# Radial MLP of the edge stream: first two layers as 64x64 PE tiles sharing both z_ps banks, odd partial sums moved to z_ps bank 1, waits and step order rearranged

A Trainium2 kernel in raw Bass, reviewed for correctness before it was run.

## The reference

~~~python
import numpy as np
import jax
import jax.numpy as jnp
def _softmax(x, axis=-1):
    return jax.nn.softmax(x, axis=axis)
def _gelu(x):
    return jax.nn.gelu(x, approximate=True)
def _silu(x):
    return jax.nn.silu(x)
def _sigmoid(x):
    return jax.nn.sigmoid(x)
def _layernorm(x, axis=-1, eps=1e-05):
    m = jnp.mean(x, axis=axis, keepdims=True)
    v = jnp.var(x, axis=axis, keepdims=True)
    return (x - m) / jnp.sqrt(v + eps)
def _scatter_add(tgt, idx, src, axis=0):
    return tgt.at[idx].add(src)
def _segment_sum(src, seg, n):
    return jax.ops.segment_sum(src, seg, n)
kernel_name = 'mk_gnn_preln_d1_gnn_r8_884bc8'
def setup_inputs(seed: int=0):
    np.random.seed(seed)
    _w = jnp.asarray
    def _rec_inputs():
        import jax
        import jax.numpy as jnp
        _gk = jax.random.key(seed)
        x = -0.000202 + 1 * jax.random.normal(jax.random.fold_in(_gk, 1), (12500, 128), jnp.float32)
        src = jax.random.randint(jax.random.fold_in(_gk, 2), (400000,), 0, 12500, jnp.int32)
        dst = jnp.minimum((12500 * jax.random.uniform(jax.random.fold_in(_gk, 3), (400000,)) ** 2.0).astype(jnp.int32), 99999)
        _o = jnp.argsort(dst, stable=True)
        src = src[_o]
        dst = dst[_o]
        edge_attr_32 = 0.000196303 + 1.00016 * jax.random.normal(jax.random.fold_in(_gk, 13), (400000, 32), jnp.float32)
        edge_weight1 = jax.random.uniform(jax.random.fold_in(_gk, 14), (400000, 1), jnp.float32, 0.0, 1)
        node_vec1 = jax.random.uniform(jax.random.fold_in(_gk, 15), (12500, 1), jnp.float32, 0.0, 1)
        return (x, src, dst, edge_attr_32, edge_weight1, node_vec1)
    x, src, dst, edge_attr_32, edge_weight1, node_vec1 = _rec_inputs()
    def _L0_gnn_setup():
        import jax, jax.numpy as jnp
        import numpy as np
        N, E = (6250, 100000)
        C, A_ALL, RAD_IN, FC1, FC2 = (128, 256, 32, 64, 64)
        H, AH, VH = (8, 16, 16)
        def _radial_mlp(x, w1, b1, w2, b2, w3, b3):
            x = jax.nn.silu(x @ w1 + b1)
            x = jax.nn.silu(x @ w2 + b2)
            return x @ w3 + b3
        def _smooth_leaky_relu(x, a=0.2):
            return 0.5 * (1.0 + a) * x + 0.5 * (1.0 - a) * x * (2.0 * jax.nn.sigmoid(x) - 1.0)
        def _segment_softmax(scores, seg, num_segments):
            m = jax.ops.segment_max(scores, seg, num_segments=num_segments)
            m = jnp.where(jnp.isfinite(m), m, 0.0)
            e = jnp.exp(scores - m[seg])
            s = jax.ops.segment_sum(e, seg, num_segments=num_segments)
            return e / (s[seg] + 1e-16)
        key = jax.random.key(seed)
        ks = jax.random.split(key, 16)
        def g(k, shape):
            scale = 1.0 / np.sqrt(shape[0])
            return jax.random.normal(k, shape, dtype=jnp.float32) * scale
        return {'node_input': jax.random.normal(ks[0], (N, C), dtype=jnp.float32), 'node_attr': jnp.ones((N, 1), jnp.float32), 'edge_attr': jax.random.uniform(ks[1], (E, 1), dtype=jnp.float32), 'edge_scalars': jax.random.normal(ks[2], (E, RAD_IN), dtype=jnp.float32), 'edge_src': jax.random.randint(ks[3], (E,), 0, N, dtype=jnp.int32), 'edge_dst': jax.random.randint(ks[4], (E,), 0, N, dtype=jnp.int32), 'batch': jnp.zeros((N,), jnp.int32), 'w_src': g(ks[5], (C, C)), 'b_src': jnp.zeros((C,), jnp.float32), 'w_dst': g(ks[6], (C, C)), 'fc_w1': g(ks[7], (RAD_IN, FC1)), 'fc_b1': jnp.zeros((FC1,), jnp.float32), 'fc_w2': g(ks[8], (FC1, FC2)), 'fc_b2': jnp.zeros((FC2,), jnp.float32), 'fc_w3': g(ks[9], (FC2, C)), 'fc_b3': jnp.zeros((C,), jnp.float32), 'w_sep': g(ks[10], (C, A_ALL)), 'b_sep': jnp.zeros((A_ALL,), jnp.float32), 'alpha_dot': jax.random.normal(ks[11], (1, H, AH), dtype=jnp.float32) * np.sqrt(2.0 / (H * AH)), 'w_proj': g(ks[12], (H * VH, C)), 'b_proj': jnp.zeros((C,), jnp.float32)}
    _L0_gnn_all = _L0_gnn_setup()
    _L0_gnn_in = {k: v for k, v in _L0_gnn_all.items() if k in ('w_src', 'b_src', 'w_dst', 'fc_w1', 'fc_b1', 'fc_w2', 'fc_b2', 'fc_w3', 'fc_b3', 'w_sep', 'b_sep', 'alpha_dot', 'w_proj', 'b_proj')}
    del _L0_gnn_all
    return {'x': x, 'src': src, 'dst': dst, 'edge_attr_32': edge_attr_32, 'edge_weight1': edge_weight1, 'node_vec1': node_vec1, 'L0_gnn_w_src': _L0_gnn_in['w_src'], 'L0_gnn_b_src': _L0_gnn_in['b_src'], 'L0_gnn_w_dst': _L0_gnn_in['w_dst'], 'L0_gnn_fc_w1': _L0_gnn_in['fc_w1'], 'L0_gnn_fc_b1': _L0_gnn_in['fc_b1'], 'L0_gnn_fc_w2': _L0_gnn_in['fc_w2'], 'L0_gnn_fc_b2': _L0_gnn_in['fc_b2'], 'L0_gnn_fc_w3': _L0_gnn_in['fc_w3'], 'L0_gnn_fc_b3': _L0_gnn_in['fc_b3'], 'L0_gnn_w_sep': _L0_gnn_in['w_sep'], 'L0_gnn_b_sep': _L0_gnn_in['b_sep'], 'L0_gnn_alpha_dot': _L0_gnn_in['alpha_dot'], 'L0_gnn_w_proj': _L0_gnn_in['w_proj'], 'L0_gnn_b_proj': _L0_gnn_in['b_proj']}
def reference(x, src, dst, edge_attr_32, edge_weight1, node_vec1, L0_gnn_w_src, L0_gnn_b_src, L0_gnn_w_dst, L0_gnn_fc_w1, L0_gnn_fc_b1, L0_gnn_fc_w2, L0_gnn_fc_b2, L0_gnn_fc_w3, L0_gnn_fc_b3, L0_gnn_w_sep, L0_gnn_b_sep, L0_gnn_alpha_dot, L0_gnn_w_proj, L0_gnn_b_proj):
    import jax
    import jax.numpy as jnp
    def _L0_gnn_ref(node_input, node_attr, edge_attr, edge_scalars, edge_src, edge_dst, batch, w_src, b_src, w_dst, fc_w1, fc_b1, fc_w2, fc_b2, fc_w3, fc_b3, w_sep, b_sep, alpha_dot, w_proj, b_proj):
        import jax, jax.numpy as jnp
        import numpy as np
        N, E = (6250, 100000)
        C, A_ALL, RAD_IN, FC1, FC2 = (128, 256, 32, 64, 64)
        H, AH, VH = (8, 16, 16)
        def _radial_mlp(x, w1, b1, w2, b2, w3, b3):
            x = jax.nn.silu(x @ w1 + b1)
            x = jax.nn.silu(x @ w2 + b2)
            return x @ w3 + b3
        def _smooth_leaky_relu(x, a=0.2):
            return 0.5 * (1.0 + a) * x + 0.5 * (1.0 - a) * x * (2.0 * jax.nn.sigmoid(x) - 1.0)
        def _segment_softmax(scores, seg, num_segments):
            m = jax.ops.segment_max(scores, seg, num_segments=num_segments)
            m = jnp.where(jnp.isfinite(m), m, 0.0)
            e = jnp.exp(scores - m[seg])
            s = jax.ops.segment_sum(e, seg, num_segments=num_segments)
            return e / (s[seg] + 1e-16)
        n_nodes = node_input.shape[0]
        n_edges = edge_src.shape[0]
        msg_src = node_input @ w_src + b_src
        msg_dst = node_input @ w_dst
        message = msg_src[edge_src] + msg_dst[edge_dst]
        rad_w = _radial_mlp(edge_scalars, fc_w1, fc_b1, fc_w2, fc_b2, fc_w3, fc_b3)
        message = message * edge_attr * rad_w
        message = message @ w_sep + b_sep
        msg_h = message.reshape(n_edges, H, AH + VH)
        alpha = _smooth_leaky_relu(msg_h[:, :, :AH])
        value = msg_h[:, :, AH:]
        score = jnp.einsum('ehk,ahk->eh', alpha, alpha_dot)
        att = _segment_softmax(score, edge_dst, n_nodes)[..., None]
        out = jax.ops.segment_sum(value * att, edge_dst, num_segments=n_nodes)
        out = out.reshape(n_nodes, H * VH)
        return out @ w_proj + b_proj
    batch0 = jnp.zeros((12500,), jnp.int32)
    h = jnp.maximum(_layernorm(x, axis=-1), 0.0)
    x = x + _L0_gnn_ref(h, node_vec1, edge_weight1, edge_attr_32, src, dst, batch0, L0_gnn_w_src, L0_gnn_b_src, L0_gnn_w_dst, L0_gnn_fc_w1, L0_gnn_fc_b1, L0_gnn_fc_w2, L0_gnn_fc_b2, L0_gnn_fc_w3, L0_gnn_fc_b3, L0_gnn_w_sep, L0_gnn_b_sep, L0_gnn_alpha_dot, L0_gnn_w_proj, L0_gnn_b_proj)
    return x
_drawn_inputs = setup_inputs
def setup_inputs(seed=0):
    import zlib
    import numpy as np
    out = dict(_drawn_inputs(seed))
    spreads = {'L0_gnn_b_src': (0.0, 0.8),
     'L0_gnn_fc_b1': (0.0, 0.8),
     'L0_gnn_fc_b2': (0.0, 0.304),
     'L0_gnn_fc_b3': (0.0, 0.1),
     'L0_gnn_b_sep': (0.0, 0.1),
     'L0_gnn_b_proj': (0.0, 0.1)}
    factors = {'L0_gnn_alpha_dot': 8.0}
    for name, (base, spread) in spreads.items():
        noise = np.random.default_rng([zlib.crc32(name.encode()), seed]).standard_normal(out[name].shape)
        drawn = base * np.exp(spread * noise) if base else spread * noise
        out[name] = jnp.asarray(drawn.astype(out[name].dtype))
    for name, factor in factors.items():
        out[name] = (out[name] * factor).astype(out[name].dtype)
    return out
~~~

## The kernel before

This version passed the check below.

Parts that the change does not touch are left out, as marked.

~~~python
import concourse.bass as bass
from concourse import mybir
from contextlib import ExitStack
P = 128
N, E, C = 12500, 400000, 128
RAD, FC = 32, 64
H, AH = 8, 16
NB = -(-N // P)
CE = 2 * P
REL_W = CE // 2
ROW_W = REL_W + CE
TE = 2 * CE
SUB = TE // P
NT = -(-E // CE)
G = 16
LAG = 30
NI = -(-(NT + NB - 1) // (2 * G)) * 2 * G
NTILE = NI // 2
NG = NTILE // G
TPAD = NI - NB + 1
EPAD = TPAD * CE
NK = NI // P
STEP = 2 ** (G - 1)
RW = 4
RSRC, RDST, REA = 0, 1, 2
HV = AH + 1
AW = H * HV
EC = E // P
BIG = 1e30
PARTS = 2
FAR = -1e6
SS = 5
NS = E // (SS * P)
NQ = -(-EPAD // TE)
# ... lines 35 to 51 left out
def gnn_kernel(nc, x, src, dst, edge_attr, edge_weight, w_src, b_src, w_dst, fc_w1, fc_b1, fc_w2, fc_b2,
               fc_w3, fc_b3, w_sep, b_sep, alpha_dot, w_proj, b_proj, attr_t, out):
    f32, i32, bf16, f32r = mybir.dt.float32, mybir.dt.int32, mybir.dt.bfloat16, mybir.dt.float32r
    ALU = mybir.AluOpType
    ACT = mybir.ActivationFunctionType
    ctx = ExitStack()
    def sb(name, shape, dt=f32):
        return ctx.enter_context(nc.sbuf_tensor(name, shape, dt))
    def dram(name, shape, dt=f32):
        return nc.dram_tensor(name, shape, dt, kind="Internal").ap()
# ... lines 62 to 83 left out
    with ctx:
# ... lines 85 to 110 left out
        z_ps = ctx.enter_context(nc.psum_tensor("z_ps", [P, 2, 512], f32))
        xT_ps = ctx.enter_context(nc.psum_tensor("xT_ps", [P, 512], f32))
        a_ps = ctx.enter_context(nc.psum_tensor("a_ps", [P, 512], f32))
        v_ps = ctx.enter_context(nc.psum_tensor("v_ps", [P, 512], f32))
        sc_ps = ctx.enter_context(nc.psum_tensor("sc_ps", [P, 512], f32))
        rad_ps = ctx.enter_context(nc.psum_tensor("rad_ps", [P, 2, 512], f32))
        PS = [z_ps[:, 0]] + [v[:, :] for v in (xT_ps, a_ps, v_ps, sc_ps)] + [z_ps[:, 1], rad_ps[:, 0], rad_ps[:, 1]]
        node_stage = ctx.enter_context(ExitStack())
        xs = node_stage.enter_context(nc.sbuf_tensor("xs", [P, NB, C], f32))
        wnode = node_stage.enter_context(nc.sbuf_tensor("wnode", [P, 2 * C], f32))
        bsrc = node_stage.enter_context(nc.sbuf_tensor("bsrc", [P, C], f32))
        XA, XZ = 32, 64
        s_x = [node_stage.enter_context(nc.semaphore(f"x_in{n}")) for n in range(3)]
        s_w = node_stage.enter_context(nc.semaphore("node_weights_in"))
        dst_next = node_stage.enter_context(nc.sbuf_tensor("dst_next", [P, EC + 1], f32))
        far = node_stage.enter_context(nc.sbuf_tensor("far", [1, EPAD - E], f32))
        zeros = node_stage.enter_context(nc.sbuf_tensor("zeros", [1, EPAD - E], f32))
        firsts = node_stage.enter_context(nc.sbuf_tensor("firsts", [1, NT - 1], f32))
        s_est = node_stage.enter_context(nc.semaphore("edges_stored"))
        tail = N - (NB - 1) * P
        with ExitStack() as part, nc.Block() as block:
            def tb(name, shape, dt=f32):
                return part.enter_context(nc.sbuf_tensor(name, shape, dt))
            def ts(name):
                return part.enter_context(nc.semaphore(name))
# ... lines 136 to 205 left out
        with ExitStack() as part, nc.Block() as block:
            def tb(name, shape, dt=f32):
                return part.enter_context(nc.sbuf_tensor(name, shape, dt))
            def ts(name):
                return part.enter_context(nc.semaphore(name))
# ... lines 211 to 243 left out
            def _(sp):
                flag = sp.value_load(unsorted[0:1, 0:1], min_val=0, max_val=1)
                with sp.If(flag == 1):
                    sp.wait_ge(s_est, 96)
                    for n, moving, n_digit, n_ops, free, loaded, vec, prod, (scat, go) in loops:
                        with sp.Fori(0, NS) as t:
# ... lines 250 to 254 left out
                            else:
                                sp.dma_start(keys[:, :, :], subtiles(records_by_low)[bass.ds(t, 1)].rearrange("o p s f -> p (o s) f")).then_inc(loaded, 16)
                            if moving:
                                rows = subtiles(edge_attr if n == 0 else attrs_by_low)
                                sp.dma_start(moved[:, :, :], rows[bass.ds(t, 1)].rearrange("o p s f -> p (o s) f")).then_inc(loaded, 16)
                    sp.wait_ge(s_c2, 2)
                    sp.dma_start(attrs[E:NQ * TE, :].rearrange("(p j) f -> p (j f)", p=P), no_rows[:, :]).then_inc(s_ain, 16)
                    sp.wait_ge(s_ain, 16)
                    sp.wait_ge(s_sorted, 1)
                    with sp.Fori(0, NQ) as t:
# ... lines 265 to 267 left out
                        sp.wait_ge(s_aTs, t + 1)
                        sp.dma_start(attr_t_sorted[bass.ds(2 * t, 2)].rearrange("c f e -> (c f) e"), rows_t[:, :]).then_inc(s_ast, 16)
                    sp.dma_start(firsts[:, :], dst_s[1:NT, 0:1].rearrange("t a -> a t"),
                                 allow_slow_non_contiguous=True).then_inc(s_est, 16)
# ... lines 272 to 304 left out
            def _(dve):
                flag = dve.value_load(unsorted[0:1, 0:1], min_val=0, max_val=1)
                with dve.If(flag == 1):
# ... lines 308 to 313 left out
                    for n, moving, n_digit, n_ops, free, loaded, vec, prod, (scat, go) in loops:
# ... lines 315 to 323 left out
                        with dve.Fori(0, NS) as t:
                            dve.wait_ge(loaded, (t + 1) * 16 * ((3 if n == 0 else 1) + int(moving)))
                            for s in range(SS):
                                def done(ins, k):
# ... lines 328 to 368 left out
        with ExitStack() as part, nc.Block() as block:
            def tb(name, shape, dt=f32):
                return part.enter_context(nc.sbuf_tensor(name, shape, dt))
            def ts(name):
                return part.enter_context(nc.semaphore(name))
            S = 7
# ... lines 375 to 435 left out
            RS, CI = 10, 7
# ... lines 437 to 444 left out
            def _(sp):
# ... lines 446 to 467 left out
                def store_rows(k):
                    u = k % 2
                    rows = slice(P * k, P * (k + 1))
                    sp.wait_ge(s_eg[u], 16 * (k // 2 + 1))
                    sp.dma_start(edge_rows[rows, REL_W:ROW_W], ea_g[:, u]).then_inc(s_out[u], 16)
                    sp.wait_ge(s_row, RS * (k + 1))
                    sp.dma_start(pen_rows[rows, :], pen[:, u]).then_inc(s_out[u], 16)
                    sp.dma_start(mask_rows[rows, :], mask[:, u]).then_inc(s_out[u], 16)
                    sp.dma_start(edge_rows[rows, 0:REL_W], rel_b[:, u].bitcast(f32)).then_inc(s_out[u], 16)
                    sp.wait_ge(s_idxd, 2 * k + 1)
                    sp.dma_start(idx_rows[8 * k:8 * (k + 1)].rearrange("g p c -> p g c"),
# ... lines 479 to 500 left out
            def _(pool):
# ... lines 502 to 505 left out
                def gather_rows(k):
# ... lines 507 to 515 left out
                    pool.indirect_dma_start(drow[:, u, 0:1], None, flat(dst_s).rearrange("(e a) -> e a", a=1),
                                            bass.IndirectOffsetOnAxis(ap=prev_c[:, k:k + 1], axis=0)).then_inc(s_dg[u], 16)
                    pool.indirect_dma_start(src_g[:, u], None, src_s, at).then_inc(s_sg[u], 16)
                    pool.indirect_dma_start(ea_g[:, u], None, ea_s, at).then_inc(s_eg[u], 16)
# ... lines 520 to 522 left out
            def _(dve):
# ... lines 524 to 570 left out
                dve.memset(table[:, :, NI:NI + 2], 0.0)
                dve.tensor_tensor(keep[:, 1:NI], blocks[:, 1:NI], blocks[:, 0:NI - 1], ALU.is_equal).then_inc(s_word, 1)
                dve.memset(keep[:, 0:1], 0.0)
                dve.tensor_copy(moves[:, :, 0], blocks[0:1, :].rearrange("o (w i) -> o w i", i=G)[:, :, 0]).then_inc(s_word, 1)
# ... lines 575 to 596 left out
                def steering(n):
                    if n == 0:
                        dve.wait_ge(s_word, 3)
                        dve.tensor_scalar(moves[:, :, 1:G], keep[0:1, :].rearrange("o (w i) -> o w i", i=G)[:, :, 1:G], -1.0, 1.0, ALU.mult, ALU.add).then_inc(s_word, 1)
                    elif n == 1:
                        dve.wait_ge(s_word, 4)
# ... lines 603 to 679 left out
                def by_group(v):
                    return v.rearrange("o (g n) -> o g n", n=G)
                dve.tensor_tensor(rows_b, by_group(inner[:, :, 0]), by_group(first[:, :, 1]), ALU.add).then_inc(s_pens, 1)
                dve.wait_ge(s_pens, 1)
                dve.tensor_tensor(rows_b, rows_b, by_group(inner[:, :, 1]), ALU.add).then_inc(s_pens, 1)
                dve.wait_ge(s_pens, 2)
                dve.tensor_tensor(rows_f, rows_b, by_group(first[:, :, 0]), ALU.add).then_inc(s_pens, 1)
                dve.wait_ge(s_pens, 3)
                dve.tensor_tensor(rows_b, rows_b, by_group(after[:, :, 0]), ALU.add).then_inc(s_pens, 1)
            @block.scalar
            def _(act):
# ... lines 691 to 695 left out
                def norm(b):
                    need(act, s_hT, b - 1)
                    act.activation(h[:, b % 2, :], xs[:, b, :], ACT.Relu, bias=shift[:, b:b + 1], scale=rstd[:, b:b + 1]).then_inc(s_h, 1)
                def copy_hT(b):
                    act.wait_ge(s_hT, b + 1)
# ... lines 701 to 721 left out
            def _(pe):
# ... lines 723 to 737 left out
                def transpose(b):
                    pe.wait_ge(s_h, b + 1)
                    need(pe, s_hTs, b - 1)
                    pe.transpose(PS[b % 2][:, 0:C], h[:, b % 2, :], ident[:, :]).then_inc(s_hT, 1)
                def product(b):
                    pe.wait_ge(s_hTs, b + 1)
                    if b == 0:
# ... lines 745 to 779 left out
        with ExitStack() as part, nc.Block() as block:
            def tb(name, shape, dt=f32):
                return part.enter_context(nc.sbuf_tensor(name, shape, dt))
            def ts(name):
                return part.enter_context(nc.semaphore(name))
            U, R, V = 4, 4, 32
            KS = 21
            AHEAD = U - 1
            UA = 8
            AHEAD_A = UA - 1
            NPAIR = NTILE // 2
            X1, X2, XF = 2 * AW, 2 * AW + 32, 2 * AW + 64
            attr = tb("attr", [P, UA, P])
            win = tb("win", [P, U, 2, PARTS, C], f32r)
            rows_bc = tb("rows_bc", [P, 2, 4, ROW_W])
            idx = tb("idx", [P, 2, 2 * G], i32)
            gath = tb("gath", [P, U, SUB, C])
            hotT = tb("hotT", [P, 4, TE], f32r)
            h1 = tb("h1", [P, 2, 2, P])
            h2 = tb("h2", [P, 2 * CE])
            apart = tb("apart", [P, 4, CE])
            row_below = tb("row_below", [P, 1])
            spare = tb("spare", [P, 1])
            rads = tb("rads", [P, 4, TE])
            msgT = tb("msgT", [P, 2, TE])
            sil = tb("sil", [P, 8, TE])
            vals = tb("vals", [P, V, SUB, H, HV])
            hot = tb("hot", [P, 4, SUB, P])
            wval = tb("wval", [P, 4, SUB, H, HV])
            run = tb("run", [P, R, 2, AW])
            rescaled = tb("rescaled", [P, AW])
            mask = tb("mask_g", [P, TE], bf16)
            pen = tb("pen_g", [P, TE + 2], bf16)
# ... lines 813 to 840 left out
            s_apart = ts("places_apart")
            def there(t):
                return not isinstance(t, int) or 0 <= t < NTILE
            def group(n):
                return not isinstance(n, int) or 0 <= n < NG
            def later(g, j, d):
                return g + (j + d) // G, (j + d) % G
            def edges(v):
# ... lines 849 to 853 left out
            def _(sp):
# ... lines 855 to 873 left out
                def load_attr(g, j, attr_v):
# ... lines 875 to 880 left out
                    for i, (c, b) in enumerate(items):
                        sp.dma_start(attr[rows, 2 * (u // 2) + i], attr_v[bass.ds(c, 1)].rearrange("o f e -> (o f) e")).then_inc(s_attr[u // 2], 16)
                    to_come[t] = [b for c, b in items]
                def load(g, j):
# ... lines 885 to 888 left out
                    for i, b in enumerate(to_come.pop(t)):
                        sp.dma_start(win[:, u, i].rearrange("p n c -> p (n c)").bitcast(f32),
                                     msg_dst[bass.ds(b, 1)].rearrange("o p c -> p (o c)")).then_inc(s_rows[k % 2], 16)
                    if t % 2 == 0:
                        need(sp, s_rads, k - 1)
                        sp.dma_start(rows_bc[:, k % 2].rearrange("p i w -> p (i w)"),
                                     edge_rows.rearrange("(k i) w -> k (i w)", i=4)[bass.ds(k, 1), :].broadcast_to((P, 4 * ROW_W))).then_inc(s_rows[k % 2], 16)
                def load_masks(n):
                    need(sp, s_soft, KS * n - 1)
                    for a in range(4):
                        rows = slice(32 * a, 32 * (a + 1))
                        sp.dma_start(mask[rows, :],
                                     mask_by_row[bass.ds(n, 1), a].rearrange("o q e -> (o q) e").unsqueeze(1).broadcast_to((4, H, TE))).then_inc(s_pm, 16)
                        sp.dma_start(pen[rows, 0:TE + 1],
                                     pen_by_row[bass.ds(n, 1), a].rearrange("o q e -> (o q) e").unsqueeze(1).broadcast_to((4, H, TE + 1))).then_inc(s_pm, 16)
                    sp.dma_start(row_pen[:, :], row_pens[bass.ds(n, 1), :].broadcast_to((H, 2 * G))).then_inc(s_pm, 16)
                    sp.dma_start(rel_first[:, :], per_item[2:3, :].rearrange("o (n i) -> (o n) i", i=2 * G)[bass.ds(n, 1), 0:1].broadcast_to((H, 1)),
                                 allow_slow_non_contiguous=True).then_inc(s_pm, 16)
                def store(g, j):
                    k = (G * g + j) // 2
                    sp.wait_ge(s_run, 4 * k + 4)
                    sp.dma_start(sums[bass.ds(4 * k, 4)].rearrange("i p c -> p i c"),
                                 run[:, 2 * (k % 2):2 * (k % 2) + 2].rearrange("p n i c -> p (n i) c")).then_inc(s_rst[k % 2], 16)
                def stepper(attr_v):
                    def step(g, j):
# ... lines 914 to 918 left out
                        if there(t) and j == 1:
                            if not (isinstance(g, int) and g == 0):
                                sp.wait_ge(s_gath[U - 1], 64 * U * g)
                                sp.dma_start(idx[:, 1], idx_rows[bass.ds(2 * g + 1, 1)].rearrange("o p c -> p (o c)")).then_inc(s_idx[1], 16)
                        if there(t) and j == 9 and group(g + 1):
                            sp.wait_ge(s_gath[U - 1], 64 * U * g + 128)
                            sp.dma_start(idx[:, 0], idx_rows[bass.ds(2 * g + 2, 1)].rearrange("o p c -> p (o c)")).then_inc(s_idx[0], 16)
                        if group(g) and j == 14:
                            load_masks(g)
# ... lines 928 to 941 left out
                for r in range(2):
                    sp.wait_ge(s_rst[r], 16 * (NPAIR // 2))
            @block.gpsimd
            def _(pool):
                def gather(g, j):
# ... lines 947 to 952 left out
                    for s in range(SUB):
                        at = SUB * (j % 8) + s
                        pool.indirect_dma_start(gath[:, u, s], None, msg_src,
                                                bass.IndirectOffsetOnAxis(ap=idx[:, j // 8, at:at + 1], axis=0)).then_inc(s_gath[u], 16)
                stream(pool, gather, NG)
            @block.vector
            def _(dve):
                def soft(n, j):
# ... lines 961 to 977 left out
                    elif j == 6:
                        dve.wait_ge(s_x1, n + 1)
                        dve.tensor_copy(ends_h[:, :], rad_ps[0:H, 1, X1:X1 + 2 * G]).then_inc(s_soft, 1)
                        dve.wait_ge(s_soft, k + 7)
                        dve.tensor_tensor_scan(carry[:, 1:G + 1], row_pen[:, 0:G], ends_h[:, 0:G], carry[:, 0:1], ALU.add, ALU.max).then_inc(s_soft, 1)
# ... lines 983 to 997 left out
                    elif j == 10:
# ... lines 999 to 1002 left out
                        dve.tensor_tensor(shifted[:, :], shifted[:, :], fwd[:, :], ALU.subtract).then_inc(s_soft, 1)
                    elif j == 12:
                        dve.wait_ge(s_exp, n + 1)
                        dve.tensor_scalar(drop[:, :], drop[:, :], -1.0, None, ALU.add).then_inc(s_soft, 1)
                        dve.tensor_scalar(drop_hot[:, :], iota_row[0:H, :], rel_first[:, :], None, ALU.is_equal).then_inc(s_soft, 1)
                        dve.wait_ge(s_soft, k + 18)
                        dve.tensor_scalar(drop_w[:, :], ident[0:H, 0:H], drop[:, :], None, ALU.mult).then_inc(s_soft, 1)
                    elif j == 14:
                        dve.wait_ge(s_fp, n + 1)
                        dve.tensor_scalar(factor[:, :], rad_ps[:, 1, XF:XF + H], 1.0, None, ALU.add).then_inc(s_soft, 1)
                def scale_rad(g, j):
                    t = G * g + j
                    k = t // 2
                    dve.wait_ge(s_rad, k + 1)
                    dve.scalar_tensor_tensor(rads[:, j % 4:j % 4 + 2].rearrange("p n (i e) -> p (n i) e", i=2),
                                             rad_ps[:, :, :].rearrange("p n (i e) -> p (n i) e", i=2), b3[:, :],
                                             rows_bc[:, k % 2, :, REL_W:ROW_W], ALU.add, ALU.mult).then_inc(s_rads, 1)
                def mark(g, j):
                    a = G * g + j
                    u = j % 4
                    if a + LAG - 2 >= NTILE:
                        need(dve, s_agg, a - 2)
                    dve.tensor_tensor(hot[:, u:u + 2].rearrange("p n s q -> p (n s) q"), iota_row[:, :].unsqueeze(1).broadcast_to((P, 2 * SUB, P)),
                                      rel_tab[:, bass.ds(SUB * a, 2 * SUB)].unsqueeze(2).broadcast_to((P, 2 * SUB, P)), ALU.is_equal).then_inc(s_hot, 1)
                def weigh(g, j):
                    a = G * g + j
# ... lines 1029 to 1036 left out
                    if j % 2:
                        product.then_inc(s_wv, 1)
                def accumulate(g, j):
                    a = G * g + j
                    r = j % R
                    dve.wait_ge(s_agg, a + 1)
                    if j % 2:
                        need(dve, s_run, 2 * a)
                    before = run[:, (j - 1) % R, 1]
                    if j == 0:
                        dve.wait_ge(s_soft, KS * g + KS)
                        dve.tensor_tensor(rescaled[:, :].rearrange("p (h k) -> p h k", h=H), before.rearrange("p (h k) -> p h k", h=H),
                                          factor[:, :].unsqueeze(2).broadcast_to((P, H, HV)), ALU.mult).then_inc(s_clear, 1)
                        dve.wait_ge(s_clear, g + 2)
                        before = rescaled[:, :]
                    if j % 2 == 0:
                        need(dve, s_rst[r // 2], 16 * (4 * g + j // R))
                    dve.scalar_tensor_tensor(run[:, r, 0], before, keep[:, bass.ds(2 * a, 1)], rad_ps[:, j % 2, 0:AW],
                                             ALU.mult, ALU.add).then_inc(s_run, 1)
                    dve.wait_ge(s_run, 2 * a + 1)
                    dve.scalar_tensor_tensor(run[:, r, 1], run[:, r, 0], keep[:, bass.ds(2 * a + 1, 1)], rad_ps[:, j % 2, AW:2 * AW],
                                             ALU.mult, ALU.add).then_inc(s_run, 1)
                def step(g, j):
                    t = G * g + j
                    if there(t):
                        dve.wait_ge(s_xT, t + 1)
                        if j % 2 == 0:
                            dve.wait_ge(s_rads, t // 2 + 1)
                        dve.tensor_tensor(msgT[:, j % 2], xT_ps[:, :], rads[:, j % 4], ALU.mult).then_inc(s_msg, 1)
                    if j % 2 == 0:
                        if there(t + 2 - LAG):
                            mark(*later(g, j, 2 - LAG))
                        if group(g - 1) and j == 14:
                            soft(g - 1, j)
                        if there(t - LAG):
                            accumulate(*later(g, j, -LAG))
                        if group(g - 1) and j != 14:
                            soft(g - 1, j)
                    else:
                        if there(t + 1 - LAG):
                            weigh(*later(g, j, 1 - LAG))
                        if there(t - LAG):
                            accumulate(*later(g, j, -LAG))
                        if there(t + 2 - LAG):
                            weigh(*later(g, j, 2 - LAG))
                        if there(t + 1):
                            scale_rad(*later(g, j, 1))
                    if there(t):
                        dve.wait_ge(s_sil, t + 1)
                        dve.scalar_tensor_tensor(sil[:, j % 8], a_ps[:, :], 0.25, sil[:, j % 8], ALU.mult, ALU.add).then_inc(s_al, 1)
                dve.memset(vals[:, :, :, :, AH], 1.0)
                dve.memset(run[:, R - 1, 1], 0.0)
                dve.memset(carry[:, :], -BIG).then_inc(s_clear, 1)
                dve.wait_ge(s_clear, 1)
                scale_rad(0, 0)
                stream(dve, step)
            @block.scalar
            def _(act):
                def first(k):
                    act.wait_ge(s_z1, k + 1)
                    act.activation(h1[:, :, :, :].rearrange("p i r e -> p r i e"), z_ps[:, 0, :].rearrange("p (r i e) -> p r i e", r=2, i=2),
                                   ACT.Silu, bias=b1[:, :]).then_inc(s_h1, 1)
                def second(k):
                    act.wait_ge(s_z2, k + 1)
                    act.activation(h2[:, :], z_ps[:, 1, :], ACT.Silu, bias=b2[:, :]).then_inc(s_h2, 1)
                def measure(g, j):
                    k = (G * g + j) // 2
                    act.wait_ge(s_rows[k % 2], 80 * (k // 2) + 80)
                    act.activation(apart[:, :, :], rows_bc[:, k % 2, :, 0:REL_W].bitcast(bf16), ACT.Square, bias=row_below[:, :]).then_inc(s_apart, 1)
                def prepare_hotT(g, j):
                    act.wait_ge(s_apart, (G * g + j) // 2 + 2)
                    act.activation(hotT[:, j % 4:j % 4 + 2].rearrange("p n (i e) -> p (n i) e", i=2), apart[:, :, :], ACT.Relu, bias=1.0, scale=-1.0).then_inc(s_hotT, 1)
                def copy_values(g, j):
                    t = G * g + j
                    act.wait_ge(s_v, t + 1)
                    act.activation(vals[:, G * (g % 2) + j, :, :, 0:AH], v_ps[:, :].rearrange("p (s h k) -> p s h k", s=SUB, h=H), ACT.Copy).then_inc(s_vout, 1)
                def step(g, j):
                    t = G * g + j
                    if there(t - 1):
                        copy_values(*later(g, j, -1))
                    if j % 2 and there(t + 1):
                        second((t + 1) // 2)
                        prepare_hotT(*later(g, j, 1))
                    if group(g - 1) and j == 12:
                        n = g - 1
                        act.wait_ge(s_wp, n + 1)
                        act.activation(wT[:, :, :].rearrange("p s n -> p (s n)"), v_ps[:, :], ACT.Copy).then_inc(s_wT, 1)
                    if there(t):
                        act.wait_ge(s_a, t + 1)
                        act.activation(sil[:, j % 8], a_ps[:, :], ACT.Silu, bias=ba[:, :]).then_inc(s_sil, 1)
                    if j % 2 and there(t + 3):
                        first((t + 3) // 2)
                    if group(g - 1) and j == 11:
                        n = g - 1
                        act.wait_ge(s_soft, KS * n + 17)
                        act.activation(shifted[:, :], shifted[:, :], ACT.Exp)
                        act.activation(drop[:, :], drop[:, :], ACT.Exp).then_inc(s_exp, 1)
                        act.activation(spare[:, :], row_below[:, :], ACT.Silu)
                    if j % 2 == 0 and there(t + 2):
                        measure(*later(g, j, 2))
                act.activation(row_below[:, :], row_number[:, :], ACT.Copy, scale=-1.0).then_inc(s_apart, 1)
                act.wait_ge(s_apart, 1)
                measure(0, 0)
                prepare_hotT(0, 0)
                first(0)
                second(0)
                first(1)
                stream(act, step)
            @block.tensor
            def _(pe):
                def z1(k, r):
                    u = k % (UA // 2)
                    if r == 0:
                        pe.wait_ge(s_attr[u], 64 * (k // (UA // 2)) + 64)
                        need(pe, s_h1, k)
                    product = pe.matmul(z_ps[:, 0, CE * r:CE * (r + 1)], lhsT=w1[:, r], rhs=attr[:, 2 * u:2 * u + 2].rearrange("p i e -> p (i e)"),
                                        start=True, stop=True)
                    if r:
                        product.then_inc(s_z1, 1)
                def z2(k):
                    pe.matmul(z_ps[:, 1, :], lhsT=w2[:, :], rhs=h1[:, :, :, :].rearrange("p i r e -> p (i r e)"), start=True, stop=True).then_inc(s_z2, 1)
                def radial(k):
                    pe.wait_ge(s_h2, k + 1)
                    for n in range(2):
                        rows = slice(FC * n, FC * (n + 1))
                        last = pe.matmul(rad_ps[:, n, :], lhsT=w3[rows, :], rhs=h2[rows, :], start=True, stop=True, tile_position=(FC * n, 0))
                    last.then_inc(s_rad, 1)
                def dst_part(g, j):
                    t = G * g + j
                    if j % 2 == 0:
                        pe.wait_ge(s_hotT, t // 2 + 1)
                    for i in range(2):
                        cols = slice(CE * i, CE * (i + 1))
                        for n in range(PARTS):
                            last = pe.matmul(xT_ps[:, cols], lhsT=win[:, j % U, i, n], rhs=hotT[:, j % 4, cols],
                                             start=(i == 0 and n == 0), stop=False, skip_group_check=True)
                    last.then_inc(s_D, 1)
                def aggregate(g, j):
                    a = G * g + j
                    if j % 2 == 0:
                        pe.wait_ge(s_wv, a // 2 + 1)
                    for i in range(2):
                        for r in range(2):
                            s = 2 * i + r
                            last = pe.matmul(rad_ps[:, j % 2, AW * i:AW * (i + 1)], lhsT=hot[:, j % 4, s], rhs=wval[:, j % 4, s].rearrange("p h k -> p (h k)"),
                                             start=(r == 0), stop=(r == 1))
                    last.then_inc(s_agg, 1)
                def scores(g, w):
                    pe.wait_ge(s_al, G * g + 4 * w + 4)
                    if w == 0:
                        need(pe, s_soft, KS * (g - 1) + 1)
                    for a in range(4):
                        last = pe.matmul(sc_ps[32 * a:32 * a + 32, :], lhsT=adot[:, w], rhs=sil[:, (4 * w + a) % 8], start=(w == 0), stop=(w == 3),
                                         tile_position=(0, 32 * a), skip_group_check=True)
                    last.then_inc(s_sc, 1)
                def soft(n, j):
                    if j == 6:
                        pe.wait_ge(s_soft, KS * n + 5)
                        pe.matmul(rad_ps[0:H, 1, X1:X1 + 2 * G], lhsT=head_of[:, :], rhs=ends[:, :], start=True, stop=True).then_inc(s_x1, 1)
                    elif j == 8:
                        pe.wait_ge(s_soft, KS * n + 9)
                        pe.matmul(rad_ps[:, 1, X2:X2 + G], lhsT=head_of_t[:, :], rhs=carry[:, 0:G], start=True, stop=True)
                        pe.matmul(rad_ps[:, 1, X2 + G:X2 + 2 * G], lhsT=head_of_t[:, :], rhs=carry[:, 19:19 + G], start=True, stop=True).then_inc(s_x2, 1)
                    elif j == 12:
                        pe.wait_ge(s_exp, n + 1)
# ... lines 1202 to 1205 left out
                    elif j == 14:
                        pe.wait_ge(s_soft, KS * n + 20)
                        pe.matmul(rad_ps[:, 1, XF:XF + H], lhsT=drop_hot[:, :], rhs=drop_w[:, :], start=True, stop=True).then_inc(s_fp, 1)
                def small_read(n, j):
                    if j in (7, 9, 15):
                        pe.wait_ge(s_soft, KS * n + {7: 7, 9: 12, 15: KS}[j])
                def step(g, j):
                    t = G * g + j
                    q = j % 2
                    if there(t):
                        pe.wait_ge(s_gath[j % U], 64 * (4 * g + j // U) + 64)
                        for s in range(SUB):
                            last = pe.matmul(xT_ps[:, s * P:(s + 1) * P], lhsT=gath[:, j % U, s], rhs=ident[:, :], is_transpose=True,
                                             start=False, stop=True, skip_group_check=True)
                        last.then_inc(s_xT, 1)
                        if there(t // 2 * 2 + 4):
                            z1(t // 2 + 2, q)
                        if q == 0:
                            pe.wait_ge(s_rads, t // 2 + 1)
                    if group(g - 1):
                        small_read(g - 1, j)
                    if there(t - LAG):
                        aggregate(*later(g, j, -LAG))
                    if group(g - 1) and j in (6, 8, 14):
                        soft(g - 1, j)
                    if j % 4 == 0 and there(t - 1):
                        scores(g if j else g - 1, j // 4 - 1 if j else 3)
                    if group(g - 1) and j == 12:
                        soft(g - 1, j)
                    if there(t):
                        pe.wait_ge(s_msg, t + 1)
                        pe.matmul(a_ps[:, :], lhsT=wa[:, :], rhs=msgT[:, q], start=True, stop=True).then_inc(s_a, 1)
                        if q and there(t + 1):
                            need(pe, s_run, 2 * (t - LAG) + 2)
                            radial((t + 1) // 2)
                        need(pe, s_vout, t)
                        if group(g - 1) and j == 12:
                            pe.wait_ge(s_wT, g)
                        for s in range(SUB):
                            last = pe.matmul(v_ps[:, s * P:(s + 1) * P], lhsT=msgT[:, q, s * P:(s + 1) * P], rhs=wv[:, :], start=True, stop=True)
                        last.then_inc(s_v, 1)
                        if q == 0 and there(t + 2):
                            z2(t // 2 + 1)
                        if there(t + 1):
                            dst_part(*later(g, j, 1))
                for r in range(2):
                    z1(0, r)
                z1(1, 0)
                z2(0)
                z1(1, 1)
                radial(0)
                dst_part(0, 0)
                stream(pe, step)
        with ExitStack() as part, nc.Block() as block:
            def tb(name, shape, dt=f32):
                return part.enter_context(nc.sbuf_tensor(name, shape, dt))
            def ts(name):
                return part.enter_context(nc.semaphore(name))
            S, NP, CH = 7, NB // 2, 14
# ... lines 1265 to 1281 left out
            def load_sums(eng, q, i):
                u = q % S
                last = eng.value_load(last_item[0:1, 2 * q + i:2 * q + i + 1], min_val=0, max_val=NI - 1)
                need(eng, s_mean, 2 * (q - S + 1))
                eng.dma_start(agg[:, u, i].rearrange("p h k -> p (h k)"), sums[bass.ds(last, 1)].rearrange("o p c -> p (o c)")).then_inc(s_in[u], 16)
            @block.sync
            def _(sp):
# ... lines 1289 to 1315 left out
            def _(dve):
# ... lines 1317 to 1346 left out
                for q in range(NP):
# ... lines 1348 to 1352 left out
                    if q % (CH // 2) == 0:
                        c = q // (CH // 2)
                        chunk = rows_x[:, CH * c:CH * (c + 1)]
                        dve.wait_ge(s_x[c % 3], 16 * (c // 3 + 1) if c < NB // CH - 1 else 16 * (c // 3 + 2))
                        dve.tensor_tensor(chunk, chunk, bproj[:, :].unsqueeze(1).broadcast_to((P, CH, C)), ALU.add).then_inc(s_xb, 1)
                    if q > 1:
# ... lines 1359 to 1400 left out
_INS = ["x", "src", "dst", "edge_attr_32", "edge_weight1", "L0_gnn_w_src", "L0_gnn_b_src", "L0_gnn_w_dst",
        "L0_gnn_fc_w1", "L0_gnn_fc_b1", "L0_gnn_fc_w2", "L0_gnn_fc_b2", "L0_gnn_fc_w3", "L0_gnn_fc_b3",
        "L0_gnn_w_sep", "L0_gnn_b_sep", "L0_gnn_alpha_dot", "L0_gnn_w_proj", "L0_gnn_b_proj"]
def kernel(**inputs):
# ... lines 1405 to 1410 left out
    for name in _INS:
# ... lines 1412 to 1415 left out
        args.append(nc.dram_tensor(f"in_{name}", a.shape, _mybir.dt.from_np(a.dtype), kind="ExternalInput").ap())
# ... lines 1417 to 1420 left out
    args.append(nc.dram_tensor("in_edge_attr_t", a.shape, _mybir.dt.from_np(a.dtype), kind="ExternalInput").ap())
    out = nc.dram_tensor("out", (N, C), _mybir.dt.float32, kind="ExternalOutput").ap()
# ... lines 1423 to 1426 left out
~~~

## The change

The first two layers of the radial MLP become 64x64 tile matmuls, so no tile multiplies the zero blocks of the block-diagonal weights, and each row tile of the array keeps its own PSUM bank. Layer one uses columns 0:256 and layer two columns 256:512 of both `z_ps` banks, and ScalarE reads them back to back once both are written. Partial sums of odd tiles move from `rad_ps[:, 1]` to `z_ps[:, 1]`, so `radial` for the next pair can be issued right after `aggregate` without waiting for the odd accumulation. `scale_rad` moves earlier on VectorE and gets its own wait for the streamed rows.

~~~diff
--- before.py
+++ after.py
@@ -787,17 +787,18 @@
             AHEAD = U - 1
             UA = 8
             AHEAD_A = UA - 1
             NPAIR = NTILE // 2
+            partial = (rad_ps[:, 0], z_ps[:, 1])
             X1, X2, XF = 2 * AW, 2 * AW + 32, 2 * AW + 64
             attr = tb("attr", [P, UA, P])
             win = tb("win", [P, U, 2, PARTS, C], f32r)
             rows_bc = tb("rows_bc", [P, 2, 4, ROW_W])
             idx = tb("idx", [P, 2, 2 * G], i32)
             gath = tb("gath", [P, U, SUB, C])
             hotT = tb("hotT", [P, 4, TE], f32r)
-            h1 = tb("h1", [P, 2, 2, P])
-            h2 = tb("h2", [P, 2 * CE])
+            h1 = tb("h1", [P, 2, CE])
+            h2 = tb("h2", [P, 2, 2, P])
             apart = tb("apart", [P, 4, CE])
             row_below = tb("row_below", [P, 1])
             spare = tb("spare", [P, 1])
             rads = tb("rads", [P, 4, TE])
@@ -1012,8 +1013,9 @@
                         dve.tensor_scalar(factor[:, :], rad_ps[:, 1, XF:XF + H], 1.0, None, ALU.add).then_inc(s_soft, 1)
                 def scale_rad(g, j):
                     t = G * g + j
                     k = t // 2
+                    dve.wait_ge(s_rows[k % 2], 80 * (k // 2) + 80)
                     dve.wait_ge(s_rad, k + 1)
                     dve.scalar_tensor_tensor(rads[:, j % 4:j % 4 + 2].rearrange("p n (i e) -> p (n i) e", i=2),
                                              rad_ps[:, :, :].rearrange("p n (i e) -> p (n i) e", i=2), b3[:, :],
                                              rows_bc[:, k % 2, :, REL_W:ROW_W], ALU.add, ALU.mult).then_inc(s_rads, 1)
@@ -1050,12 +1052,12 @@
                         dve.wait_ge(s_clear, g + 2)
                         before = rescaled[:, :]
                     if j % 2 == 0:
                         need(dve, s_rst[r // 2], 16 * (4 * g + j // R))
-                    dve.scalar_tensor_tensor(run[:, r, 0], before, keep[:, bass.ds(2 * a, 1)], rad_ps[:, j % 2, 0:AW],
+                    dve.scalar_tensor_tensor(run[:, r, 0], before, keep[:, bass.ds(2 * a, 1)], partial[j % 2][:, 0:AW],
                                              ALU.mult, ALU.add).then_inc(s_run, 1)
                     dve.wait_ge(s_run, 2 * a + 1)
-                    dve.scalar_tensor_tensor(run[:, r, 1], run[:, r, 0], keep[:, bass.ds(2 * a + 1, 1)], rad_ps[:, j % 2, AW:2 * AW],
+                    dve.scalar_tensor_tensor(run[:, r, 1], run[:, r, 0], keep[:, bass.ds(2 * a + 1, 1)], partial[j % 2][:, AW:2 * AW],
                                              ALU.mult, ALU.add).then_inc(s_run, 1)
                 def step(g, j):
                     t = G * g + j
                     if there(t):
@@ -1076,12 +1078,12 @@
                         if there(t + 1 - LAG):
                             weigh(*later(g, j, 1 - LAG))
                         if there(t - LAG):
                             accumulate(*later(g, j, -LAG))
+                        if there(t + 1):
+                            scale_rad(*later(g, j, 1))
                         if there(t + 2 - LAG):
                             weigh(*later(g, j, 2 - LAG))
-                        if there(t + 1):
-                            scale_rad(*later(g, j, 1))
                     if there(t):
                         dve.wait_ge(s_sil, t + 1)
                         dve.scalar_tensor_tensor(sil[:, j % 8], a_ps[:, :], 0.25, sil[:, j % 8], ALU.mult, ALU.add).then_inc(s_al, 1)
                 dve.memset(vals[:, :, :, :, AH], 1.0)
@@ -1093,13 +1095,16 @@
             @block.scalar
             def _(act):
                 def first(k):
                     act.wait_ge(s_z1, k + 1)
-                    act.activation(h1[:, :, :, :].rearrange("p i r e -> p r i e"), z_ps[:, 0, :].rearrange("p (r i e) -> p r i e", r=2, i=2),
-                                   ACT.Silu, bias=b1[:, :]).then_inc(s_h1, 1)
+                    act.activation(h1[:, :, :], z_ps[:, :, 0:CE], ACT.Silu, bias=b1[:, :]).then_inc(s_h1, 1)
                 def second(k):
-                    act.wait_ge(s_z2, k + 1)
-                    act.activation(h2[:, :], z_ps[:, 1, :], ACT.Silu, bias=b2[:, :]).then_inc(s_h2, 1)
+                    if k + 1 < NPAIR:
+                        act.wait_ge(s_z1, k + 2)
+                    else:
+                        act.wait_ge(s_z2, k + 1)
+                    act.activation(h2[:, :, :, :].rearrange("p i r e -> p r i e"), z_ps[:, :, CE:2 * CE].rearrange("p r (i e) -> p r i e", i=2),
+                                   ACT.Silu, bias=b2[:, :]).then_inc(s_h2, 1)
                 def measure(g, j):
                     k = (G * g + j) // 2
                     act.wait_ge(s_rows[k % 2], 80 * (k // 2) + 80)
                     act.activation(apart[:, :, :], rows_bc[:, k % 2, :, 0:REL_W].bitcast(bf16), ACT.Square, bias=row_below[:, :]).then_inc(s_apart, 1)
@@ -1113,20 +1118,21 @@
                 def step(g, j):
                     t = G * g + j
                     if there(t - 1):
                         copy_values(*later(g, j, -1))
+                    if j % 2 == 0 and there(t + 2):
+                        second(t // 2 + 1)
+                        if there(t + 4):
+                            first(t // 2 + 2)
                     if j % 2 and there(t + 1):
-                        second((t + 1) // 2)
                         prepare_hotT(*later(g, j, 1))
                     if group(g - 1) and j == 12:
                         n = g - 1
                         act.wait_ge(s_wp, n + 1)
                         act.activation(wT[:, :, :].rearrange("p s n -> p (s n)"), v_ps[:, :], ACT.Copy).then_inc(s_wT, 1)
                     if there(t):
                         act.wait_ge(s_a, t + 1)
                         act.activation(sil[:, j % 8], a_ps[:, :], ACT.Silu, bias=ba[:, :]).then_inc(s_sil, 1)
-                    if j % 2 and there(t + 3):
-                        first((t + 3) // 2)
                     if group(g - 1) and j == 11:
                         n = g - 1
                         act.wait_ge(s_soft, KS * n + 17)
                         act.activation(shifted[:, :], shifted[:, :], ACT.Exp)
@@ -1143,24 +1149,34 @@
                 first(1)
                 stream(act, step)
             @block.tensor
             def _(pe):
-                def z1(k, r):
+                def z1(k):
                     u = k % (UA // 2)
-                    if r == 0:
-                        pe.wait_ge(s_attr[u], 64 * (k // (UA // 2)) + 64)
-                        need(pe, s_h1, k)
-                    product = pe.matmul(z_ps[:, 0, CE * r:CE * (r + 1)], lhsT=w1[:, r], rhs=attr[:, 2 * u:2 * u + 2].rearrange("p i e -> p (i e)"),
-                                        start=True, stop=True)
-                    if r:
-                        product.then_inc(s_z1, 1)
-                def z2(k):
-                    pe.matmul(z_ps[:, 1, :], lhsT=w2[:, :], rhs=h1[:, :, :, :].rearrange("p i r e -> p (i r e)"), start=True, stop=True).then_inc(s_z2, 1)
-                def radial(k):
-                    pe.wait_ge(s_h2, k + 1)
+                    pe.wait_ge(s_attr[u], 64 * (k // (UA // 2)) + 64)
                     for n in range(2):
                         rows = slice(FC * n, FC * (n + 1))
-                        last = pe.matmul(rad_ps[:, n, :], lhsT=w3[rows, :], rhs=h2[rows, :], start=True, stop=True, tile_position=(FC * n, 0))
+                        for r in range(2):
+                            last = pe.matmul(z_ps[FC * r:FC * (r + 1), n, 0:CE], lhsT=w1[rows, r, rows],
+                                             rhs=attr[rows, 2 * u:2 * u + 2].rearrange("p i e -> p (i e)"), start=True, stop=True,
+                                             tile_position=(FC * n, FC * r))
+                    last.then_inc(s_z1, 1)
+                def z2(k):
+                    for r in range(2):
+                        rows = slice(FC * r, FC * (r + 1))
+                        for n in range(2):
+                            last = pe.matmul(z_ps[FC * n:FC * (n + 1), r, CE:2 * CE], lhsT=w2[rows, rows], rhs=h1[rows, n, :], start=True, stop=True,
+                                             tile_position=(FC * r, FC * n))
+                    last.then_inc(s_z2, 1)
+                def layers_read(k):
+                    if k + 1 < NPAIR:
+                        pe.wait_ge(s_h1, k + 2)
+                    else:
+                        pe.wait_ge(s_h2, k + 1)
+                def radial(k):
+                    for n in range(2):
+                        rows = slice(FC * n, FC * (n + 1))
+                        last = pe.matmul(rad_ps[:, n, :], lhsT=w3[rows, :], rhs=h2[rows].rearrange("p i r e -> p (i r e)"), start=True, stop=True, tile_position=(FC * n, 0))
                     last.then_inc(s_rad, 1)
                 def dst_part(g, j):
                     t = G * g + j
                     if j % 2 == 0:
@@ -1177,9 +1193,9 @@
                         pe.wait_ge(s_wv, a // 2 + 1)
                     for i in range(2):
                         for r in range(2):
                             s = 2 * i + r
-                            last = pe.matmul(rad_ps[:, j % 2, AW * i:AW * (i + 1)], lhsT=hot[:, j % 4, s], rhs=wval[:, j % 4, s].rearrange("p h k -> p (h k)"),
+                            last = pe.matmul(partial[j % 2][:, AW * i:AW * (i + 1)], lhsT=hot[:, j % 4, s], rhs=wval[:, j % 4, s].rearrange("p h k -> p (h k)"),
                                              start=(r == 0), stop=(r == 1))
                     last.then_inc(s_agg, 1)
                 def scores(g, w):
                     pe.wait_ge(s_al, G * g + 4 * w + 4)
@@ -1217,43 +1233,45 @@
                         for s in range(SUB):
                             last = pe.matmul(xT_ps[:, s * P:(s + 1) * P], lhsT=gath[:, j % U, s], rhs=ident[:, :], is_transpose=True,
                                              start=False, stop=True, skip_group_check=True)
                         last.then_inc(s_xT, 1)
-                        if there(t // 2 * 2 + 4):
-                            z1(t // 2 + 2, q)
+                        need(pe, s_run, 2 * (t - LAG))
                         if q == 0:
                             pe.wait_ge(s_rads, t // 2 + 1)
+                        elif there(t + 1):
+                            layers_read((t + 1) // 2)
                     if group(g - 1):
                         small_read(g - 1, j)
                     if there(t - LAG):
                         aggregate(*later(g, j, -LAG))
                     if group(g - 1) and j in (6, 8, 14):
                         soft(g - 1, j)
+                    if q and there(t) and there(t + 1):
+                        radial((t + 1) // 2)
+                    if q == 0 and there(t) and there(t + 2):
+                        z2(t // 2 + 1)
+                    if q == 0 and there(t) and there(t + 4):
+                        z1(t // 2 + 2)
                     if j % 4 == 0 and there(t - 1):
                         scores(g if j else g - 1, j // 4 - 1 if j else 3)
                     if group(g - 1) and j == 12:
                         soft(g - 1, j)
                     if there(t):
                         pe.wait_ge(s_msg, t + 1)
                         pe.matmul(a_ps[:, :], lhsT=wa[:, :], rhs=msgT[:, q], start=True, stop=True).then_inc(s_a, 1)
-                        if q and there(t + 1):
-                            need(pe, s_run, 2 * (t - LAG) + 2)
-                            radial((t + 1) // 2)
                         need(pe, s_vout, t)
                         if group(g - 1) and j == 12:
                             pe.wait_ge(s_wT, g)
                         for s in range(SUB):
                             last = pe.matmul(v_ps[:, s * P:(s + 1) * P], lhsT=msgT[:, q, s * P:(s + 1) * P], rhs=wv[:, :], start=True, stop=True)
                         last.then_inc(s_v, 1)
-                        if q == 0 and there(t + 2):
-                            z2(t // 2 + 1)
                         if there(t + 1):
                             dst_part(*later(g, j, 1))
-                for r in range(2):
-                    z1(0, r)
-                z1(1, 0)
+                z1(0)
+                pe.wait_ge(s_h1, 1)
                 z2(0)
-                z1(1, 1)
+                z1(1)
+                layers_read(0)
                 radial(0)
                 dst_part(0, 0)
                 stream(pe, step)
         with ExitStack() as part, nc.Block() as block:
~~~

## The check

The check is the build for the chip, then a run in the instruction-level simulator with its race detector on. The run must end, and the outputs must be finite and agree with the reference within bounds. The ways it can end:

A. it passes
B. a data race: two accesses to the same memory (SBUF, PSUM or DRAM) that nothing orders, a PSUM bank conflict among them
C. a semaphore race: a wait that different increments can meet, or an increment or clear that is not ordered with a wait and can change what the wait sees
D. deadlock or hang: instructions wait on each other for ever, whether the build finds the cycle, the simulator stops, or the run times out
E. NaN or inf turns up in an output or on the way
F. wrong values: finite, but they differ from the reference by more than the check allows
G. a read of memory that was never written or still holds another tile's data, or an access out of bounds
H. the build refuses the kernel: no space, an operand or instruction that the hardware rules do not allow, or a check of the builder such as low-precision accumulation
I. the chip stops the program with an error

## The review, before the run

Notation: pair m is tiles 2m and 2m+1, LAG = 30, NTILE = 832, NPAIR = 416.

**Layout.** Layer one writes partition (r,f), bank n, columns (i,e). `h1[P,2,CE]` keeps that form. Layer two contracts rows r and writes partition (n,f), bank r. `second` permutes "p r i e" into `h2[p,i,r,e]`, so `radial` reads (i r e) as before. The old code already needed `w1` block diagonal in n, `w2` block diagonal, and both biases repeated every 64 partitions.

**PE tiles.** In z1, z2 and `radial`, row tile 0 writes only bank 0 of its buffer and row tile 64 only bank 1. This avoids the collision between row tiles that the Trainium skill's PSUM page describes. Column tiles take disjoint partitions. Every z1 and z2 matmul is its own group. A later `start=True` clears only written bits, not the unread layer-two data.

**z_ps, PE against ScalarE.**
- PE step 2m issues z2(m+1), then z1(m+2).
- `second(m+1)` waits `s_z1 >= m+3`, which covers both in PE order. `first(m+2)` follows it.
- At step 2m+1, `layers_read(m+1)` waits `s_h1 >= m+3`, so both reads end before the odd `aggregate` or the next z2.
- Last pair: z1(415) is at t=826 and z2(415) at t=828. `second(415)` falls back to `s_z2 >= 416`, and `layers_read(415)` to `s_h2 >= 416`. Both counts are reached.

**z_ps[:, 1], PE against VectorE.** Odd partials fill 0:272 and spill 16 columns into layer two's half. z2 and z1 at step t=2m follow `need(pe, s_run, 2 * (t - LAG))`, which means `accumulate(t-31)` is done. For t >= NTILE that wait is skipped. `aggregate(a)` with a even still waits `s_wv`, incremented by `weigh(a+1)` after `accumulate(a-1)`. That covers the reuse of both partial banks.

**rad_ps.**
- Bank 0: `radial` at odd t follows `s_run >= 2(t-30)`, so `accumulate(t-31)` has read it. The even `aggregate` waits `s_rads`.
- Bank 1: softmax scratch is written at j = 6, 8, 14. `small_read` at 7, 9, 15 still precedes `radial`.

**h1 and h2.** z2(m+1) is covered by `layers_read(m)` on the previous odd step. `first(m+2)` overwrites h1 only after z1(m+2), hence after z2(m+1). `second(m+1)` overwrites h2 after `radial(m)`, one PE step earlier.

**rows_bc, the place of least trust.** `second(k)` now precedes `measure(k)`, so `s_rad` no longer implies that the rows arrived. The added `s_rows` wait (5 DMAs x 16 = 80 per pair) covers `scale_rad`. The refill for pair k waits `s_rads >= k-1`, which no longer implies that `measure(k-2)` finished. The same `load` refills the window slot of tile 2k, which must wait for `dst_part(2k-4)`. That waits `s_hotT >= k-1`, hence `measure(k-2)`. The window wait is in lines not shown, but `s_D` has no other visible use.

**Reordered scale_rad.** It waits for `radial` at the same PE step, which needs no later `weigh`. `wT` reuse at j=12 stays ordered: PE passes `aggregate`, with its `s_wv` wait, before `soft(12)`.

**Symbolic tests.** `k + 1 < NPAIR` runs on plain Python numbers, since the stream is unrolled. `mark` already branches on `a + LAG - 2 >= NTILE` in the same way. A true result picks the correct steady-state branch.

**Deadlock.** In step 2m, z1 precedes the a and v matmuls. Up to `first(m+2)`, ScalarE waits in this step only for z1 and the previous v. PE step 2m+1 then waits on ScalarE step 2m. Prologue: z1(0), first(0), z2(0), z1(1), second(0), first(1), radial(0). It closes.

**Numerics.** Only products with zeros are dropped. Shapes match, and no new unwritten memory is read.

Chances: A 86, B 5, C 1, D 3, E 0.5, F 1.5, G 0.5, H 2, I 0.5.

Forecast: A

## The result

The version passed the check. It also gave the right result on a Trainium2 chip.

## Which parts matter

Each of these was run through the same check:

- the change without its part at lines 1016 to 1057 (from `dve.wait_ge(s_rad, k + 1)`) of the kernel before: failed with a data race ("RaceCondition: Single-core race (core 0) / READ(rows_bc) without proper synchronization with prior op WRITE(rows_bc) that updates edge_rows_in0 to 128, but this READ only waited on edge_rows_in0 >= 80. The prior op is SDMA packets on HWDGE queue of SP (qSPDynamicHW) engines 0,1,2,3,4,5,6,7,8,9,10,11,12,13,14,15 (#339 on engine 0). / Prior Instruction I-5156 :  SP DMACopy wait:S[rad_scaled]>=1 out=[dt.float32@rows_bc_set:[[3072, 128], [1, 1536]]] in=[dt.float32@edge_rows_set+3072:[[0, 128], [1, 1536]]] queue=qSPDynamicHW mode=Copy oob_is_err=True cce_op=A")
- the change without its part at lines 1080 to 1118 (from `if there(t + 2 - LAG):`) of the kernel before: was refused by the build ("IndexError: too many indices for AP: access pattern is 3-dimensional, but 4 were indexed /   line 1435, in kernel: gnn_kernel(nc, *args, out) /   line 1095, in gnn_kernel: @block.scalar")

## Why

The version passed the check and gave the right result on a Trainium2 chip. The run with a part left out decides one place. The others rest on tracing printed lines.

**Arrival of `rows_bc`.** Before the change, ScalarE ran `measure(k)` at an even step and `second(k)` at the next odd step. `radial(k)` waited on `s_h2`, so `s_rad` implied that `measure` had already waited for the rows.

Now `second(k)` and `first(k + 1)` come ahead of `measure(k)` in the same even step, and `layers_read` waits on `s_h1`. `s_rad` therefore no longer implies that the rows are there.

The new line `dve.wait_ge(s_rows[k % 2], 80 * (k // 2) + 80)` replaces that implication. Each pair brings four window loads and one row load, 5 x 16 = 80.

The run without the part from line 1016 raced. Its write waits `S[rad_scaled]>=1` and reads offset 3072 = 2 x 1536, so it is the row load of pair 2. That load takes the semaphore to 128 = 80 + 48, and the reader had waited only for 80. The added wait asks for 160 there.

The message does not name the reader. `measure` kept its own wait, which leaves `scale_rad`, issued for pair 2 at step t = 3.

That run also restored the old operands in `accumulate`. The first `accumulate` comes only at t = 30, so the run says nothing about them.

**`z_ps`, TensorE against ScalarE.** At step 2m, z2(m+1) precedes z1(m+2). `second(m+1)` waits `s_z1 >= m+3`, and `first(m+2)` follows it on ScalarE. At step 2m+1, `layers_read(m+1)` waits `s_h1 >= m+3` before the odd `aggregate` reuses bank 1.

That protects real data: partials fill 2 x 136 = 272 columns and run over into the layer-two half. An aggregate ahead of this wait could overwrite unread values (not run).

**Partials.** `need(pe, s_run, 2 * (t - LAG))` means `accumulate(t-31)` has finished. At odd t this frees `rad_ps[:, 0]` for `radial`. The odd tile's own partial is now in `z_ps[:, 1]`, so the former `+ 2` is not needed. At even t it frees `z_ps[:, 1]` for z2 and z1, and `s_wv` in `aggregate` gives the same order.

**Row tiles.** In z1 and z2 each row tile writes a bank of its own. The Trainium skill's PSUM page says that two row tiles writing one bank and quadrant collide. Indexing the bank by the column tile instead would break this (not run).

**Ends of the stream.** `pe.wait_ge(s_h1, 1)` keeps z2(0) behind `first(0)`; before, the first matmul of z1(1) gave that wait. For pair 415 no later z1 exists, so `second` takes `s_z2 >= 416` and `layers_read` takes `s_h2 >= 416`; both counts are reached.

**Layout.** The run without lines 1080 to 1118 was refused, since the old `first` indexes the now three-dimensional `h1` with four indices. It shows only that the parts must change together. It tests neither the ordering nor the earlier place of `scale_rad`.

**Not settled.** `need(sp, s_rads, k - 1)` no longer proves that `measure(k-2)` has left the row slot before the refill. The pass shows that something orders them. The window-slot wait is the likely one, but its lines are left out.

## On a chip

A simulator pass alone leaves open how the chip treats overlapping 64-row and 64-column tiles and close access to the `z_ps` banks by three engines; the Trainium skill's PSUM page says the hardware raises an error on a bank collision rather than waiting. For this version the stated result adds that a Trainium2 chip gave the right values. That chip result by itself does not cover other timings.

## The review in hindsight

The forecast was right. The step that decided it was to ask what `s_rad` still implies once ScalarE's order changes: "`second(k)` now precedes `measure(k)`, so `s_rad` no longer implies that the rows arrived. The added `s_rows` wait (5 DMAs x 16 = 80 per pair) covers `scale_rad`." The run without that part raced on `rows_bc`, with counts 80 and 128 that fit this accounting. Naming `rows_bc` as the place of least trust was therefore well aimed.

The review then asked the opposite question, whether the refill may still overwrite rows that `measure` reads. It found that `s_rads >= k-1` no longer answers that and pointed to the window slot through `dst_part` and `s_hotT`. It said that the window wait itself is not visible. That remains an inference, which the pass agrees with but does not identify.

Its check of the last pair, 416 against 416 on both `s_z2` and `s_h2`, and its observation that `s_wv` covers the drain once t reaches NTILE, agree with the printed code. The branch on `k + 1 < NPAIR` was judged from a like test in `mark`; the passing run agrees with that. No real flaw stands out.

## What to carry to other kernels

When instructions on one engine change order, list what each semaphore further down used to prove through that order, and for every lost proof find another wait that still gives it or add a direct one. Here moving the activations ahead of `measure` cost VectorE its proof that the DMA had landed, and one added wait for the whole pair's count restored it. Ask the same about the refill of the buffer, since its old wait may have leaned on the same order. With row-tiled matmuls of one tiling mode, check that different row tiles write different PSUM banks or quadrants, or that a wait or an explicit drain orders them.
